# A change to a kernel

A Trainium2 kernel in raw Bass. Each change is traced through the code before it is run; then its result is given, and at the end why.

## The inputs

From the reference program:

~~~python
kernel_name = 'mk_adaln_d1_jaxref_r4_19ba95'
~~~

The reference program's inputs, by name, type and shape:

~~~text
L0_attn_u: float32 [2, 2048, 512]
L0_attn_W_in: float32 [2320, 512]
L0_attn_W_conv: float32 [1280, 1, 4]
L0_attn_b_conv: float32 [1280]
L0_attn_dt_bias: float32 [16]
L0_attn_A_log: float32 [16]
L0_attn_Dp: float32 [16]
L0_attn_norm_w: float32 [1024]
L0_attn_W_out: float32 [512, 1024]
L0_ffn_wq_gate: int32 [1408, 512]
L0_ffn_s_gate: float32 [1408]
L0_ffn_wq_up: int32 [1408, 512]
L0_ffn_s_up: float32 [1408]
L0_ffn_wq_down: int32 [512, 1408]
L0_ffn_s_down: float32 [512]
L0_c: float32 [2, 512]
L0_wmod: float32 [512, 3072]
~~~

## The kernel

This version passes the check below. Parts that the changes do not touch are left out, as marked.

~~~python
from contextlib import ExitStack
import concourse.bass as bass
from concourse import mybir
F32 = mybir.dt.float32
FR = mybir.dt.float32r
I32 = mybir.dt.int32
ALU = mybir.AluOpType
ACT = mybir.ActivationFunctionType
AX_X = mybir.AxisListType.X
P = 128
EPS = 1e-5
FLOOR = 0.25
# ... lines 13 to 16 left out
def before(n):
    return n - 1
def after(n):
    return n + 1
def wait(eng, sem, n, per, c):
    v = count(n, per, c)
    if v > 0:
        eng.wait_ge(sem, v)
# ... lines 25 to 28 left out
def column_halves(nc, out, lhsT, rhs):
    for i in (0, P // 2):
        s = slice(i, i + P // 2)
        mm = nc.tensor.matmul(out[s, :], lhsT[:, s], rhs, start=True, stop=True, tile_position=(0, i))
# ... lines 33 to 35 left out
class Setup:
    ROWS = 3
    GROUP = 32
    def __init__(self, nc, T, A, sem):
        self.nc, self.T, self.A = nc, T, A
        KD = T.D // P
        Z, X0 = T.DI - T.ZQ, T.DI + T.H
        self.c_in, self.param_in, self.row_in, self.wout_in = (
            sem(s) for s in ("c_in", "param_in", "row_in", "wout_in"))
        self.mod_in = [[sem(f"mod_in{s}_{half}") for half in range(2)] for s in range(6)]
        self.silu_c_done, self.mod_done, self.mod_read, self.cols_done, self.cols_read = (
            sem(s) for s in ("silu_c_done", "mod_done", "mod_read", "cols_done", "cols_read"))
        self.gate_step, self.spread_done, self.rows_done, self.rows_read = (
# ... lines 49 to 55 stand in the diff
        block = lambda t, k, n: t[:, 0:k * n].rearrange("p (k n) -> p k n", n=n)
        self.stage = [(block(flat(A.siluz), KD, T.ZQ + T.H), 0, KD, Z, X0),
                      (block(flat(A.raw), KD, 5 * P), 0, KD, X0, X0 + 5 * P),
                      (block(flat(A.xc[1]), KD, 5 * P), 0, KD, X0 + 5 * P, X0 + 10 * P),
                      (block(A.S[0], 2, 4 * P), 0, 2, 0, 4 * P),
# ... lines 61 to 68 left out
        self.mod_rows = [flat(A.zdt[1])[:, 0:T.D], A.XD[:, 0:T.D]]
# ... lines 70 to 77 stand in the diff
        T, A = self.T, self.A
        r = 0
        for src in (T.bconv, T.normw, T.sgate_in, T.sup_in, T.sdown):
# ... lines 81 to 88 left out
    def sync(self, sp, load_x):
        nc, T, A = self.nc, self.T, self.A
        KF = len(self.wo_stage)
# ... lines 92 to 107 left out
        for s in range(2, 6):
            if s in (2, 4):
                sp.wait_ge(self.mod_done, s - 1)
            elif s == 3:
                sp.wait_ge(self.win_low, 1)
                sp.wait_ge(self.param_turned, 1)
            else:
# ... lines 115 to 126 stand in the diff
        nc.gpsimd.memset(A.Btok[:], 0.0).then_inc(self.wide_cleared, 1)
# ... lines 128 to 147 left out
        A = self.A
# ... lines 149 to 158 left out
        nc, A = self.nc, self.A
# ... lines 160 to 169 left out
    def exp_A(self, act):
        act.wait_ge(self.row_in, 16 * self.ROWS)
        self.nc.scalar.activation(self.A.negA[:], self.A.negA[:], ACT.Exp).then_inc(self.a_done, 1)
# ... lines 173 to 191 stand in the diff
        self.nc.vector.scalar_tensor_tensor(A.Wolo[:, k, :], w, A.normw[:, k:k + 1],
                                            A.Wohi[:, k, :].bitcast(F32), ALU.mult, ALU.subtract) \
            .then_inc(self.wout_low, 1)
    def read_params(self, dve):
        nc, T, A = self.nc, self.T, self.A
# ... lines 197 to 215 left out
        nc, A = self.nc, self.A
# ... lines 217 to 241 left out
        T, A = self.T, self.A
        self.nc.vector.tensor_tensor(T.gate2c[:], T.gate2c[:], A.sdown.unsqueeze(2).broadcast_to([P, T.D // P, 2]),
                                     ALU.mult).then_inc(self.gate_step, 1)
    def tensor(self, pe, transpose_ln):
        pe.wait_ge(self.silu_c_done, 1)
        self.section(pe, 0)
        self.section(pe, 1)
        pe.wait_ge(self.const_step, 6)
        self.turn_cols(pe, 0)
        transpose_ln()
        self.turn_cols(pe, 1)
        pe.wait_ge(self.win_low, 1)
    def section(self, pe, s):
        KD = self.T.D // P
# ... lines 256 to 265 left out
        A = self.A
# ... lines 267 to 277 left out
    def turn_params(self, pe):
        T, A = self.T, self.A
# ... lines 280 to 283 left out
        for k in range(4):
            mm = self.nc.tensor.transpose(self.turned[:, r + k * m:r + (k + 1) * m], w[:, k, :], A.ident[0:m, 0:m])
        mm.then_inc(self.param_turned, 1)
    def gate_rows(self, pe):
        A = self.A
        for b in range(2):
            pe.wait_ge(self.spread_done, b + 1)
            pe.wait_ge(self.mod_read, 5 + b)
            for k in range(self.T.D // P):
                mm = self.nc.tensor.matmul(A.psum[5 + b][:, k * P:(k + 1) * P], A.gsp[b][:, k, :], A.ident[:],
                                           start=True, stop=True)
            mm.then_inc(self.rows_done, 1)
# ... lines 296 to 309 stand in the diff
    sem = lambda name: ctx.enter_context(nc.semaphore(name))
    setup = Setup(nc, T, A, sem)
    resid_in, cs_out = sem("resid_in"), sem("cs_out")
    wq_in, wq_out, widened, measured, top_step = (
        sem(s) for s in ("wq_in", "wq_out", "widened", "measured", "top_step"))
    ghi_done, glo_done = sem("ghi_done"), sem("glo_done")
    x_in, x1_out = ([sem(f"{s}{c}") for c in range(NC)] for s in ("x_in", "x1_out"))
    cs_in = [sem(f"cs_in{f}") for f in range(2)]
# ... lines 318 to 323 stand in the diff
    stats_step, normed, split, softplus_step, sums_step = (
        sem(s) for s in ("stats_step", "normed", "split", "softplus_step", "sums_step"))
    conv_even, conv_odd = sem("conv_even"), sem("conv_odd")
    tail_step, diff_done, G_masked, M_done, Xdec_done = (
        sem(s) for s in ("tail_step", "diff_done", "G_masked", "M_done", "Xdec_done"))
    yoff_read, ydiag_read, S_step = sem("yoff_read"), sem("ydiag_read"), sem("S_step")
    rstd_step, XD_done, y_summed, gate_z, gated, rs_step, out_step = (
        sem(s) for s in ("rstd_step", "XD_done", "y_summed", "gate_z", "gated", "rs_step", "out_step"))
    accs, tps = A.psum[0:2], A.psum[2:4]
    small, yoff, ydiag, state = A.psum[4:8]
    x_d, x1_d = T.x, T.x1
    hT = (A.hThi, A.hTlo)
    h32 = A.XD[:, :].rearrange("p (k t) -> p k t", k=KD)
# ... lines 337 to 375 stand in the diff
        return 4 * NC * u + k - 2 * min(u, 2) - (min(k, 2) if u < 2 else 0) - (4 if u == N - 1 else 0)
# ... lines 377 to 388 left out
# ... lines 389 to 398 stand in the diff
        return n != 0
# ... lines 400 to 410 left out
    def _(sp):
        def rows(t, b, n, c):
# ... lines 413 to 420 stand in the diff
                sp.dma_start(A.xl[c][:], rows(x_d, b, n, c) if n != N else rows(x1_d, 0, 0, c)) \
# ... lines 422 to 424 left out
        def load_wq(n, s):
            q = wq_chunk(n, s)
            wait(sp, measured, q, 1, 0)
            wait(sp, wq_out, q, 16, 0)
            sp.dma_start(A.wst[:].bitcast(I32), wq_rows(T.wq, q)).then_inc(wq_in, 16)
        def store_wq(n, s):
            q = wq_chunk(n, s)
            wait(sp, widened, q, 1, 1)
            sp.dma_start(wq_rows(T.wf, q), A.wst[:]).then_inc(wq_out, 16)
        def load_resid(u, b, c):
            if c:
                wait(sp, x1_out[0], u, 16, 16)
# ... lines 437 to 446 stand in the diff
            if n in EXTRA:
                load_wq(n, -1)
# ... lines 449 to 454 left out
                    spread_sums(sp, u, 1, f)
# ... lines 456 to 462 stand in the diff
                sp.dma_start(T.cs_d.rearrange("c h l -> (c h) l"), A.csT[:]).then_inc(cs_out, 16)
                wait(sp, cs_out, n, 16, 16)
                if n == 0:
# ... lines 466 to 477 stand in the diff
                    a_wait(sp, a_filled, n, ("z", 3), 1)
                    sp.wait_ge(wq_out, NWQ * 16)
                    ff.load_weights(sp)
# ... lines 481 to 487 stand in the diff
# ... lines 488 to 491 left out
    def _(pool):
# ... lines 493 to 501 left out
        def rstd_next(n):
            if n != N:
                rstd(after(n))
# ... lines 505 to 511 stand in the diff
            nc.gpsimd.tensor_tensor(A.XD[:].rearrange("p (h d) -> p h d", h=H),
# ... lines 513 to 532 stand in the diff
            if bef:
# ... lines 534 to 544 stand in the diff
    @block.scalar
# ... lines 546 to 552 stand in the diff
                    k = 2 * j + q
                    last = nc.scalar.activation(h32[:, k, :], ps[:, q * SC:(q + 1) * SC], ACT.Identity,
                                                bias=T.modc[:, 2 * (n == N), k, b:b + 1],
                                                scale=T.modc[:, 2 * (n == N) + 1, k, b:b + 1])
                last.then_inc(t_emptied, 1)
        def widen(n, s):
            wait(act, wq_in, wq_chunk(n, s), 16, 16)
            nc.scalar.activation(A.wst[:], A.wst[:].bitcast(I32), ACT.Copy, bias=-ZERO_POINT) \
                .then_inc(widened, 1)
        def measure(n, s):
            q = wq_chunk(n, s)
            wait(act, wq_out, q, 16, 16)
            nc.scalar.activation(A.wst[:], A.wst[:], ACT.Square, accum_out=A.wsq[:, q:q + 1]).then_inc(measured, 1)
# ... lines 566 to 568 left out
        def measure_second(n):
            if n != N - 1:
                measure(n, 1)
# ... lines 572 to 574 left out
        def widen_second(n):
            if n != N - 1:
                widen(n, 1)
# ... lines 578 to 598 left out
        def evac_zdt(n, b, c):
            ps = a_wait(act, a_filled, n, ("zdt", c), 1)
            if c == 0:
                wait(act, gated, before(n), NC, 0)
                wait(act, softplus_step, before(n), SP_STEPS, 0)
            nc.scalar.activation(A.zdt[b][:, c, :], ps[:, 0:ZQ + H], ACT.Copy).then_inc(a_emptied, 1)
        def silu_q(n, b):
            a_wait(act, a_emptied, n, ("zdt", 1), 1)
            z = A.zdt[b][:, :, 0:ZQ]
# ... lines 608 to 614 stand in the diff
                    wait_for(act, Xdec_done, Xdec_count(u, c))
# ... lines 616 to 638 stand in the diff
# ... lines 639 to 641 left out
        def exp_decay(u, c, f):
# ... lines 643 to 651 left out
            nc.scalar.activation(x, x, ACT.Exp, scale=-1.0).then_inc(decay_done, 1)
# ... lines 653 to 655 left out
        def square(u, c):
# ... lines 657 to 667 stand in the diff
# ... lines 668 to 692 left out
# ... lines 693 to 719 stand in the diff
# ... lines 720 to 751 left out
            if own:
# ... lines 753 to 755 left out
# ... lines 756 to 767 stand in the diff
# ... lines 768 to 773 left out
            if bef:
                evac_g(n, u, 1, 0)
                evac_g(n, u, 1, 1)
# ... lines 777 to 784 stand in the diff
            if nxt:
                evac_ln(after(n), 1 - b, n)
            if own:
                silu_z(n, 3)
# ... lines 789 to 796 stand in the diff
                exp_decay(n, 0, 1)
        def drain():
# ... lines 799 to 811 left out
# ... lines 812 to 830 stand in the diff
    @block.vector
    def _(dve):
# ... lines 833 to 840 left out
        def norm(n, turn_n, c):
            wait(dve, rstd_step, n, 2 * NC, 2 * c + 2)
# ... lines 843 to 849 stand in the diff
# ... lines 850 to 934 left out
        def heads(x, f):
            return x[:, f * W:(f + 1) * W].rearrange("p (h d) -> p h d", h=HH)
# ... lines 937 to 943 stand in the diff
            o = 2 * NC * H + c * H
            nc.vector.tensor_tensor(A.X[:].rearrange("p (h d) -> p h d", h=H),
                                    A.X[:].rearrange("p (h d) -> p h d", h=H),
                                    A.e3[:, o:o + H].unsqueeze(2).broadcast_to([P, H, HD]),
# ... lines 948 to 956 stand in the diff
# ... lines 957 to 989 left out
        def read_state(u, b, c, f):
# ... lines 991 to 994 left out
            if fresh(u, c):
                nc.vector.tensor_copy(s, state[:, 0:W]).then_inc(S_step, 1)
            else:
                wait_for(dve, S_step, S_count(u, 4 * c + 2))
# ... lines 999 to 1009 stand in the diff
# ... lines 1010 to 1017 left out
        def first():
# ... lines 1019 to 1087 left out
            setup.wout_lo(dve, 3)
            setup.wout_lo(dve, 4)
# ... lines 1090 to 1095 stand in the diff
            if bef:
# ... lines 1097 to 1189 left out
                stats(after(n), 1)
# ... lines 1191 to 1196 stand in the diff
            if own:
# ... lines 1198 to 1211 left out
                split_h(after(n), n, 1)
# ... lines 1213 to 1218 stand in the diff
            mask_G(u)
# ... lines 1220 to 1248 left out
            ff.hidden(dve, 0, 6)
# ... lines 1250 to 1255 stand in the diff
            ff.norm(dve, 1, 1)
# ... lines 1257 to 1263 stand in the diff
    @block.tensor
# ... lines 1265 to 1271 stand in the diff
                    for q in range(2):
                        k = 2 * j + q
                        mm = nc.tensor.transpose(ps[:, q * SC + c * P:q * SC + (c + 1) * P],
                                                 A.xl[c][:, k * P:(k + 1) * P], A.ident[:])
                mm.then_inc(t_filled, 1)
        def product(out, pairs, parts):
            last = len(pairs) * len(parts) - 1
            i = 0
            for wp, ap in parts:
                for lhs, rhs in pairs:
                    mm = nc.tensor.matmul(out, lhs(wp, ap), rhs(wp, ap), start=(i == 0), stop=(i == last))
# ... lines 1283 to 1316 left out
        def cumulate(n):
# ... lines 1318 to 1322 left out
            mm = nc.tensor.matmul(small[0:NC * H, 2 * P:3 * P], a, A.triu[:], start=True, stop=True)
# ... lines 1324 to 1329 left out
        def transpose_x(n, u, b, c):
# ... lines 1331 to 1344 stand in the diff
                return
            s = slice(c * P, (c + 1) * P)
            wait(pe, silu_done, u, MX, MX)
# ... lines 1348 to 1350 left out
            else:
                wait_for(pe, S_step, S_count(before(u), 0))
            nc.tensor.matmul(yoff[:, 0:W], A.xc[1 - b][:, MX - 1, s], A.S[1 - b][:, f * W:(f + 1) * W],
# ... lines 1354 to 1360 stand in the diff
                pe.wait_ge(setup.rows_read, 2)
            if ps is state:
# ... lines 1363 to 1368 stand in the diff
                                   A.X[:, g * HD:(g + 1) * HD])
            mm.then_inc(ydiag_done, 1)
        def states(n, u, c, f):
# ... lines 1372 to 1378 stand in the diff
                wait(pe, ydiag_read, u, 2 * NC, 2 * c + 2)
                wait_for(pe, S_step, S_count(u, 4 * c))
            nc.tensor.matmul(state[:, 0:W], A.Btok[:], A.X[:, f * W:(f + 1) * W],
# ... lines 1382 to 1411 stand in the diff
                    for k in halves[f]:
                        nc.tensor.matmul(ps[:], A.gThi[:, k, :], Wo[w][:, k, :], start=(k == 0 and w == 0), stop=False)
# ... lines 1414 to 1424 stand in the diff
            project_zdt(n, 1)
            setup.turn_params(pe)
            pe.wait_ge(setup.win_low, 2)
# ... lines 1428 to 1522 left out
        def drain(project):
            n, u, b = N, N - 1, 0
# ... lines 1525 to 1533 stand in the diff
# ... lines 1534 to 1558 left out
# ... lines 1559 to 1565 stand in the diff
    HID_GROUPS = ((0, 1), (1, 3), (3, 7), (7, 11))
    DOWN_GROUPS = ((0, 5), (5, 11))
    def __init__(self, nc, T, B, sem):
        self.nc, self.T, self.B = nc, T, B
        self.KD, self.KH = T.D // P, T.HID // P
        self.N = len(self.TURNS)
        self.NC = [size // P for _, _, size in self.TURNS]
        self.first = [sum(self.NC[:t]) for t in range(self.N + 1)]
        self.uses = [[sum(n > c for n in self.NC[:t]) for c in range(4)] for t in range(self.N + 1)]
        self.resid_in = sem("ff_resid_in")
        self.x_in, self.out_sent = ([sem(f"{s}{c}") for c in range(4)] for s in ("ff_x_in", "ff_out_sent"))
        self.t_filled, self.t_emptied = sem("ff_t_filled"), sem("ff_t_emptied")
# ... lines 1578 to 1587 left out
        self.row_banks, self.tps, self.downs = (bank[1], bank[4]), (bank[2], bank[5]), (bank[6], bank[7])
# ... lines 1589 to 1592 left out
    def hidden_tile(self, t, part, m):
        B, KH = self.B, self.KH
# ... lines 1595 to 1598 left out
        b, start, _ = self.TURNS[t]
        return tensor[b][start + c * P:start + (c + 1) * P, :]
    def load_weights(self, sp):
        T, B = self.T, self.B
# ... lines 1603 to 1617 left out
        B, T = self.B, self.T
# ... lines 1619 to 1658 left out
    def evac_ln(self, act, t, tiles):
        T, B, KD = self.T, self.B, self.KD
        b, _, size = self.TURNS[t]
# ... lines 1662 to 1668 left out
    def scalar(self, act):
        KD = self.KD
# ... lines 1671 to 1778 left out
    def tensor(self, pe, drain, last_bank_free):
        pe.wait_ge(self.flag_step, 2)
        wide = pe.value_load(self.B.flag[0:1, 0:1], min_val=0, max_val=1)
        with pe.If(wide == 0):
            self.program(pe, FR, drain, last_bank_free)
        with pe.Else():
            self.program(pe, F32, drain, last_bank_free)
# ... lines 1786 to 1833 left out
def adaln_block(nc, T):
    T.D, T.DI, T.CD, T.H, T.HD, T.S, T.HID = 512, 1024, 1280, 16, 64, 2048, 1408
    T.NIN = T.DI + T.CD + T.H
    T.SC, T.SC2 = 256, 512
    T.ZQ = 256
    KD, KI, MX, KH = T.D // P, T.DI // P, T.CD // P, T.HID // P
    NC = T.SC // P
    T.x1 = nc.dram_tensor("x1_scratch", [2, T.S, T.D], F32, kind="Internal").ap()
    T.wf = nc.dram_tensor("widened_scratch", list(T.wq.shape), F32, kind="Internal").ap()
    T.cs_d = nc.dram_tensor("sums_scratch", [NC, T.H, P], F32, kind="Internal").ap()
    with ExitStack() as outer:
        def sb(ctx, name, shape, dt=F32):
            return ctx.enter_context(nc.sbuf_tensor(name, shape, dt))
        psum = [outer.enter_context(nc.psum_tensor(f"bank{i}", [P, 512], F32)) for i in range(8)]
        T.modc = sb(outer, "modc", [P, 4, KD, 2])
        T.neg_half = sb(outer, "neg_half", [P, 1])
        T.gate2c, T.wtop = sb(outer, "gate2_cols", [P, KD, 2]), sb(outer, "wtop", [P, 1])
        T.params = sb(outer, "params", [P, MX + KI + 2 * KH + KD])
        T.sgate, T.sup = T.params[:, MX + KI:MX + KI + KH], T.params[:, MX + KI + KH:MX + KI + 2 * KH]
# ... lines 1853 to 1856 left out
        T.gate_row = [sb(outer, f"gate_row{b}", [P, T.D]) for b in range(2)]
        with ExitStack() as ctx:
            A = Tensors()
            A.psum, A.ident = psum, ident
            A.Whi, A.Wlo = sb(ctx, "W_in_high", [P, KD, T.NIN], FR), sb(ctx, "W_in_low", [P, KD, T.NIN], FR)
            A.raw = sb(ctx, "conv_in", [P, MX, 3 + T.SC])
            xc0, S0 = sb(ctx, "xBC0", [P, MX, T.SC]), sb(ctx, "state0", [P, T.DI])
            zdt0 = sb(ctx, "z_dt0", [P, NC, T.ZQ + T.H])
# ... lines 1865 to 1873 stand in the diff
            A.gate1c = sb(ctx, "gate1_cols", [P, KD, 2])
            A.gtmp = [sb(ctx, f"gate_sign{i}", [P, KD, 2]) for i in range(2)]
# ... lines 1876 to 1882 stand in the diff
            A.tail = [sb(ctx, f"conv_tail{b}", [P, MX, 3]) for b in range(2)]
            A.xc = [xc0, sb(ctx, "xBC1", [P, MX, T.SC])]
            A.siluz = sb(ctx, "silu_z", [P, NC, T.DI - T.ZQ])
            A.zdt = [zdt0, sb(ctx, "z_dt1", [P, NC, T.ZQ + T.H])]
# ... lines 1887 to 1893 left out
# ... lines 1894 to 1901 stand in the diff
# ... lines 1902 to 1935 left out
    T = Tensors()
    T.x = put("x", inputs["L0_attn_u"])
# ... lines 1938 to 1940 left out
    T.winT = put("W_inT", np.concatenate([w_in[:, :di], w_in[:, -h:], w_in[:, di:-h]], axis=1))
    T.woutT = put("W_outT", np.asarray(inputs["L0_attn_W_out"]).T)
    T.wconv = put("W_conv", inputs["L0_attn_W_conv"])
    T.bconv = put("b_conv", inputs["L0_attn_b_conv"])
    T.dtb = put("dt_bias_in", inputs["L0_attn_dt_bias"])
    T.alog = put("A_log", inputs["L0_attn_A_log"])
    T.Dp = put("Dp", inputs["L0_attn_Dp"])
    T.normw = put("norm_w", inputs["L0_attn_norm_w"])
    wq = [np.ascontiguousarray(np.asarray(inputs[f"L0_ffn_wq_{w}"]).T).reshape(-1, 512) for w in ("gate", "up", "down")]
    T.wq = put("wqT", np.concatenate(wq, axis=0))
    T.sgate_in = put("s_gate", inputs["L0_ffn_s_gate"])
    T.sup_in = put("s_up", inputs["L0_ffn_s_up"])
    T.sdown = put("s_down", inputs["L0_ffn_s_down"])
    T.cT = put("cT_in", np.asarray(inputs["L0_c"]).T)
    T.wmod = put("w_mod", inputs["L0_wmod"])
    T.out = nc.dram_tensor("out", inputs["L0_attn_u"].shape, F32, kind="ExternalOutput").ap()
# ... lines 1957 to 1959 left out
~~~

## The check

Each version is built for the chip and then run in the instruction-level simulator with its race detector on. The run must end, and the outputs must be finite and agree with the reference within bounds. A version can fail by a data race, a semaphore race, a deadlock, NaN or inf, wrong values, a read of memory that it has not written, or a refusal by the build. The simulator fills memory that was never written with NaN and refuses most reads of bytes that still belong to an earlier tile.

## Change 1, to the kernel above

~~~diff
--- before.py
+++ after.py
@@ -49,7 +49,7 @@
             sem(s) for s in ("gate_step", "spread_done", "rows_done", "rows_read"))
         self.param_turned, self.param_read = sem("param_turned"), sem("param_read")
         self.win_high, self.win_low, self.const_step = sem("win_high"), sem("win_low"), sem("const_step")
-        self.a_done, self.a_ready, self.wout_scaled = sem("a_done"), sem("a_ready"), sem("wout_scaled")
+        self.a_done, self.a_ready = sem("a_done"), sem("a_ready")
         self.wout_high, self.wout_low = sem("wout_high"), sem("wout_low")
         self.wide_cleared, self.pick_done = sem("wide_cleared"), sem("pick_done")
         flat = lambda t: t[:, :, :].rearrange("p a b -> p (a b)")
@@ -70,8 +70,7 @@
         self.wide_c = A.Btok[:].rearrange("p (k j) -> p k j", k=KD)
         self.cols = [A.psum[7][:, 2 * KD * s:2 * KD * (s + 1)].rearrange("p (k b) -> p k b", b=2) for s in range(6)]
         self.gates = {2: A.gate1c, 5: T.gate2c}
-        self.wo_stage = [A.ob[:], A.xr[:], A.S[0][:, 0:T.D], A.S[1][:, 0:T.D], A.S[1][:, T.D:2 * T.D],
-                         A.yt[:, 0:T.D], A.yt[:, T.D:2 * T.D]]
+        self.wo_stage = [A.wst[:], A.xr[:]] + [t[:, h * T.D:(h + 1) * T.D] for t in (A.S[0], A.S[1], A.yt) for h in range(2)]
         self.prow, self.wrow = flat(A.Gm)[:, 0:P], A.X[:, 0:4 * P]
         self.turned = A.psum[4]
     def load_params(self, act):
@@ -115,12 +114,9 @@
                 sp.wait_ge(self.win_low, 3)
             section(s)
         for k in range(KF):
-            if k in (2, 3):
-                sp.wait_ge(self.win_low, k + 2)
-            elif k == 5:
-                sp.wait_ge(self.win_low, len(self.stage))
+            if k in (2, 4, 6):
+                sp.wait_ge(self.win_low, k // 2 + 3)
             sp.dma_start(self.wo_stage[k], T.woutT[k * P:(k + 1) * P, :]).then_inc(self.wout_in, 16)
-        sp.dma_start(A.Wo[:], T.woutT[KF * P:, :].rearrange("(k p) n -> p k n", p=P)).then_inc(self.wout_in, 16)
     def gpsimd(self, pool, rstd):
         nc, T, A = self.nc, self.T, self.A
         step = self.const_step
@@ -173,19 +169,12 @@
     def read_gate_row(self, act, b):
         act.wait_ge(self.rows_done, b + 1)
         self.nc.scalar.activation(self.T.gate_row[b][:], self.A.psum[5 + b][:], ACT.Copy).then_inc(self.rows_read, 1)
-    def wout_hi(self, act):
-        A = self.A
-        act.wait_ge(self.wout_in, 16 * (len(self.wo_stage) + 1))
-        for k, w in enumerate(self.wo_stage):
-            self.nc.scalar.activation(A.Wohi[:, k, :], w, ACT.Identity, scale=A.normw[:, k:k + 1]) \
-                .then_inc(self.wout_high, 1)
-    def wout_scale(self, act):
-        A, KF = self.A, len(self.wo_stage)
-        act.wait_ge(self.wout_in, 16 * (KF + 1))
-        for k in range(self.T.DI // P - KF):
-            w = A.Wo[:, k, :]
-            self.nc.scalar.activation(w, w, ACT.Identity, scale=A.normw[:, KF + k:KF + k + 1]) \
-                .then_inc(self.wout_scaled, 1)
+    def wout_hi(self, act, k):
+        A, w = self.A, self.wo_stage[k]
+        if k == 0:
+            act.wait_ge(self.wout_in, 16 * len(self.wo_stage))
+        self.nc.scalar.activation(A.Wohi[:, k, :], w, ACT.Identity, scale=A.normw[:, k:k + 1]) \
+            .then_inc(self.wout_high, 1)
     def wout_lo(self, dve, k):
         A, w = self.A, self.wo_stage[k]
         dve.wait_ge(self.wout_high, k + 1)
@@ -296,14 +285,13 @@
 def mixer_stage(nc, T, A, ff, ctx):
     D, DI, H, HD = T.D, T.DI, T.H, T.HD
     KD, KI = D // P, DI // P
-    KF = KI - 1
     MX = T.CD // P
     SC, NC = T.SC, T.SC // P
     N = 2 * T.S // SC
     HH = H // 2
     W = HH * HD
     SP_STEPS = 17
-    T_USES, A_USES = 12, 18
+    T_USES, E_USES, A_USES = 12, 8, 16
     X0 = DI + H
     ZQ = T.ZQ
     Z = DI - ZQ
@@ -318,6 +306,7 @@
     cs_done, G_done = sem("cs_done"), sem("G_done")
     a_filled, a_emptied = sem("a_filled"), sem("a_emptied")
     t_filled, t_emptied = sem("t_filled"), sem("t_emptied")
+    out_filled, out_scaled = sem("out_filled"), sem("out_scaled")
     yoff_done, ydiag_done, state_done = sem("yoff_done"), sem("ydiag_done"), sem("state_done")
     silu_done, siluq_done, e3_done, edt_done, decay_done, sq_done = (
         sem(s) for s in ("silu_done", "siluq_done", "e3_done", "edt_done", "decay_done", "sq_done"))
@@ -337,39 +326,53 @@
     Win = (A.Whi, A.Wlo)
     Wo = (A.Wohi, A.Wolo)
     PARTS = ((0, 0), (0, 1), (1, 0))
-    A_ORDER = [("zdt", 0), ("zdt", 1)] + [("m", m) for m in range(9)] + [("out", 0)] + \
-              [("m", m) for m in range(9, MX)] + [("z", j) for j in range(4)] + [("out", 1)]
+    A_ORDER = [("zdt", 0), ("zdt", 1)] + [("m", m) for m in range(MX)] + [("z", j) for j in range(4)]
     T_ORDER = [("x", 0, 0), ("x", 0, 1), ("x", 0, 2), ("x", 1, 0), ("x", 1, 1), ("x", 1, 2),
                ("g", 0, 0), ("g", 0, 1), ("g", 1, 0), ("g", 1, 1), ("ln", 0), ("ln", 1)]
-    def a_slot(n, key):
-        if n == 0:
-            return [k for k in A_ORDER if k[0] != "out"].index(key), 0
-        order = A_ORDER if n != N else [k for k in A_ORDER if k[0] == "out"]
-        return order.index(key), -2
     def a_wait(eng, sem_, n, key, back):
-        r, off = a_slot(n, key)
-        wait(eng, sem_, n, A_USES, off + r + back)
-        return accs[r % 2] if n != N else state
-    def t_slot(n, key):
-        if n == -1:
-            return key[1], 0, 0
-        if n == 0:
-            return key[1], 2, 0
-        order = T_ORDER if n != N else [k for k in T_ORDER if k[0] != "ln" and k != ("x", 1, 2)]
-        return order.index(key), -8, n
-    def t_wait(eng, sem_, n, key, back):
-        r, off, m = t_slot(n, key)
-        wait(eng, sem_, m, T_USES, off + r + back)
-        return tps[(r + off) % 2 if n != N else 0]
+        r = A_ORDER.index(key)
+        wait(eng, sem_, n, A_USES, r + back)
+        return accs[r % 2]
+    def out_bank(n):
+        return ydiag if n != N else state
+    def wait_for(eng, sem_, v):
+        if v > 0:
+            eng.wait_ge(sem_, v)
+    def t_order(n):
+        return T_ORDER if n != N else [k for k in T_ORDER if k[0] != "ln" and k != ("x", 1, 2)]
+    def t_bank(n, key):
+        return tps[0] if n == N else tps[key[1] if n < 1 else T_ORDER.index(key) % 2]
+    def t_full(eng, n, key):
+        if n < 1:
+            eng.wait_ge(t_filled, 2 * (n + 1) + key[1] + 1)
+        else:
+            eng.wait_ge(t_filled, T_USES * n - 8 + t_order(n).index(key) + 1)
+        return t_bank(n, key)
+    def t_read(eng, n, key):
+        if n < 1:
+            eng.wait_ge(t_emptied, 2 * (n + 1) + key[1] + 1)
+        else:
+            eng.wait_ge(t_emptied, E_USES * n - 4 + [k for k in t_order(n) if k[0] != "g"].index(key) + 1)
+    def t_free(eng, n, key):
+        if n < 1:
+            wait_for(eng, t_emptied, 2 * n + key[1] + 1)
+            return t_bank(n, key)
+        order = t_order(n)
+        r = order.index(key) - (2 if n != N else 1)
+        if r < 0:
+            eng.wait_ge(t_emptied, E_USES * n - 4 + r + 1)
+        elif order[r][0] == "g":
+            _, c, f = order[r]
+            wait(eng, glo_done, before(n), 2 * NC, 2 * c + f + 1)
+        else:
+            t_read(eng, n, order[r])
+        return t_bank(n, key)
     def ydiag_bank(n, f):
         return state if f and n != N else ydiag
     def fresh(u, c):
         return u < 2 and c == 0
     def final(u, c):
         return u >= N - 2 and c == NC - 1
-    def wait_for(eng, sem_, v):
-        if v > 0:
-            eng.wait_ge(sem_, v)
     def yoff_count(u, k):
         return 2 * NC * u + k - 2 * min(u, 2) - (min(k, 2) if u < 2 else 0)
     def S_count(u, k):
@@ -389,10 +392,10 @@
     def has_own(n):
         return n != N
     NWQ = T.wq.shape[0] // P
-    EXTRA = (6, 11)
+    EXTRA = (4, 7, 9, 12)
     assert NWQ == 2 * N + 1
     def wq_chunk(n, s):
-        return 2 * n + s + sum(n >= e for e in EXTRA)
+        return 2 * before(n) + s + sum(n >= e for e in EXTRA)
     def wq_rows(t, q):
         return t[q * P:(q + 1) * P, :]
     def has_before(n):
@@ -413,8 +416,7 @@
             return t[b][bass.ds(start_token(n, SC) + c * P, P), :]
         def load_x(n, b):
             if n != 0:
-                r, off, m = t_slot(-1 if n == 1 else before(before(n)), ("ln", 1))
-                wait(sp, t_filled, m, T_USES, off + r + 1)
+                t_full(sp, -1 if n == 1 else before(before(n)), ("ln", 1))
             for c in range(NC):
                 if n == N:
                     sp.wait_ge(x1_out[c], 16)
@@ -437,10 +439,10 @@
             else:
                 wait(sp, x1_out[NC - 1], u, 16, 0)
             if u == 0 and c == 0:
-                sp.wait_ge(setup.wout_low, KF)
+                sp.wait_ge(setup.wout_low, KI)
             sp.dma_start(A.xr[:], rows(x_d, 1 - b, u, c)).then_inc(resid_in, 16)
         def store_x1(u, b, c):
-            wait(sp, out_step, u, 2 * NC, 2 * (c + 1))
+            wait(sp, out_step, u, NC, c + 1)
             sp.dma_start(rows(x1_d, 1 - b, u, c), A.xr[:]).then_inc(x1_out[c], 16)
         def turn(n, b):
             u = before(n)
@@ -456,7 +458,8 @@
             if n in EXTRA:
                 store_wq(n, -1)
             if has_own(n):
-                load_wq(n, 0)
+                if n != 0:
+                    load_wq(n, 0)
                 wait(sp, sums_step, n, 3, 3)
                 for f in range(2):
                     wait(sp, cs_in[f], n, 16 * NC, 0)
@@ -466,12 +469,15 @@
                     sp.wait_ge(setup.mod_done, 5)
                 for f in range(2):
                     spread_sums(sp, n, 0, f)
-                store_wq(n, 0)
+                if n != 0:
+                    store_wq(n, 0)
             if has_before(n):
                 store_x1(u, b, 0)
                 load_resid(u, b, 1)
             if has_own(n):
-                if n != N - 1:
+                if n == 0:
+                    pass
+                elif n != N - 1:
                     load_wq(n, 1)
                     store_wq(n, 1)
                 else:
@@ -481,7 +487,7 @@
             if has_before(n):
                 store_x1(u, b, 1)
             if n == N - 1:
-                t_wait(sp, t_filled, n, ("ln", 1), 1)
+                t_full(sp, n, ("ln", 1))
                 ff.load_x(sp, 1)
         turns(prologue, lambda: turn(0, 0), turn)
         turn(N, 0)
@@ -505,7 +511,7 @@
             else:
                 ff.rstd(pool, 1)
         def times_D(n, u, c):
-            t_wait(pool, t_emptied, n, ("x", c, 1), 1)
+            t_read(pool, n, ("x", c, 1))
             wait(pool, sq_done, u, NC, c)
             if c == 0:
                 wait(pool, split, n, 2 * NC, 2 * NC)
@@ -513,20 +519,12 @@
                                     A.X[:].rearrange("p (h d) -> p h d", h=H),
                                     A.Drow[:].unsqueeze(2).broadcast_to([P, H, HD]), ALU.mult).then_inc(XD_done, 1)
         def inv_rms(n, u, c):
-            if u != 0:
-                r, off = a_slot(u, ("out", c))
-                wait(pool, a_emptied, u, A_USES, off + r + 1)
+            wait(pool, out_scaled, u, NC, c + 1 - NC)
             wait(pool, sq_done, u, NC, c + 1)
             nc.gpsimd.tensor_scalar(A.rs[:, c:c + 1], A.ssq[:, c:c + 1], 1.0 / DI, EPS, ALU.mult, ALU.add) \
                 .then_inc(rs_step, 1)
             wait(pool, rs_step, u, 2 * NC, 2 * c + 1)
             nc.gpsimd.tensor_tensor(A.rs[:, c:c + 1], A.rs[:, c:c + 1], T.neg_half[:], ALU.pow).then_inc(rs_step, 1)
-        def residual(n, u, b, c):
-            a_wait(pool, a_emptied, n, ("out", c), 1)
-            nc.gpsimd.tensor_tensor(A.ob[:], A.ob[:], T.gate_row[1 - b][:], ALU.mult).then_inc(out_step, 1)
-            wait(pool, out_step, u, 2 * NC, 2 * c + 1)
-            wait(pool, resid_in, u, NC * 16, (c + 1) * 16)
-            nc.gpsimd.tensor_tensor(A.xr[:], A.ob[:], A.xr[:], ALU.add).then_inc(out_step, 1)
         def turn(n, b):
             u = before(n)
             own, bef, nxt = has_own(n), has_before(n), has_next(n)
@@ -534,11 +532,9 @@
                 times_D(n, u, 0)
                 times_D(n, u, 1)
                 inv_rms(n, u, 0)
-                residual(n, u, b, 0)
             rstd_next(n)
             if bef:
                 inv_rms(n, u, 1)
-                residual(n, u, b, 1)
         turns(lambda: setup.gpsimd(pool, lambda: rstd(0)), lambda: turn(0, 0), turn)
         turn(N, 0)
         ff.gpsimd(pool)
@@ -546,7 +542,7 @@
     def _(act):
         def evac_ln(n, b, turn_n):
             for j in range(2):
-                ps = t_wait(act, t_filled, turn_n, ("ln", j), 1)
+                ps = t_full(act, turn_n, ("ln", j))
                 if j == 0 and turn_n != -1:
                     wait(act, sq_done, before(turn_n), NC, NC)
                 for q in range(2):
@@ -608,7 +604,7 @@
             nc.scalar.activation(z, z, ACT.Silu).then_inc(siluq_done, 1)
         def evac_x(n, u, c):
             for f in range(2):
-                ps = t_wait(act, t_filled, n, ("x", c, f), 1)
+                ps = t_full(act, n, ("x", c, f))
                 if f == 0:
                     wait(act, ydiag_done, u, 2 * NC, 2 * c)
                     wait_for(act, state_done, state_count(u, 2 * c))
@@ -616,23 +612,17 @@
                     wait(act, XD_done, u, NC, c)
                 nc.scalar.activation(A.X[:, f * W:(f + 1) * W], ps[:, 0:W], ACT.Copy).then_inc(t_emptied, 1)
         def evac_B(n, u, c):
-            ps = t_wait(act, t_filled, n, ("x", c, 2), 1)
+            ps = t_full(act, n, ("x", c, 2))
             wait_for(act, state_done, state_count(u, 2 * c))
             nc.scalar.activation(A.Btok[:], ps[:, 0:P], ACT.Copy).then_inc(t_emptied, 1)
         def evac_g(n, u, c, f):
-            ps = t_wait(act, t_filled, n, ("g", c, f), 1)
+            ps = t_full(act, n, ("g", c, f))
             if f == 0 and c:
-                a_wait(act, a_filled, n, ("out", 0), 1)
-            elif f == 0 and u != 0:
-                a_wait(act, a_filled, u, ("out", 1), 1)
-            k = min(4 * f + 4, KF)
-            nc.scalar.activation(A.gThi[:, 4 * f:k, :].rearrange("p k t -> p (k t)"), ps[:, 0:(k - 4 * f) * P],
-                                 ACT.Copy).then_inc(ghi_done, 1)
-        def evac_g_last(n, u, c):
-            ps = t_wait(act, t_filled, n, ("g", c, 1), 1)
-            wait(act, glo_done, u, 2 * NC, 2 * c + 2)
-            nc.scalar.activation(A.gT[:, :, :].rearrange("p k t -> p (k t)"), ps[:, (KF - 4) * P:W], ACT.Copy) \
-                .then_inc(t_emptied, 2)
+                wait(act, out_filled, u, NC, 1)
+            elif f == 0:
+                wait(act, out_filled, u, NC, 0)
+            nc.scalar.activation(A.gThi[:, 4 * f:4 * f + 4, :].rearrange("p k t -> p (k t)"), ps[:, 0:W], ACT.Copy) \
+                .then_inc(ghi_done, 1)
         def exp_sums(u):
             wait(act, sums_step, u, 3, 3)
             wait_for(act, S_step, S_count(u, 0))
@@ -657,11 +647,6 @@
             wait(act, gated, u, NC, c + 1)
             wait(act, rs_step, u, 2 * NC, 2 * c + 2 - 2 * NC)
             nc.scalar.activation(A.XD[:], A.yt[:], ACT.Square, accum_out=A.ssq[:, c:c + 1]).then_inc(sq_done, 1)
-        def scale_out(n, u, c):
-            ps = a_wait(act, a_filled, n, ("out", c), 1)
-            wait(act, rs_step, u, 2 * NC, 2 * c + 2)
-            wait(act, out_step, u, 2 * NC, 2 * c)
-            nc.scalar.activation(A.ob[:], ps[:], ACT.Identity, scale=A.rs[:, c:c + 1]).then_inc(a_emptied, 1)
         def first():
             n, b = 0, 0
             setup.exp_A(act)
@@ -693,27 +678,29 @@
             silu_tile(n, b, 5)
             evac_tile(n, b, 8)
             setup.read_mod(act, 5)
-            widen(n, 0)
             evac_tile(n, b, 9)
             silu_tile(n, b, 6)
-            setup.wout_hi(act)
+            setup.wout_hi(act, 0)
+            setup.wout_hi(act, 1)
+            setup.wout_hi(act, 2)
+            setup.wout_hi(act, 3)
+            setup.wout_hi(act, 4)
+            setup.wout_hi(act, 5)
+            setup.wout_hi(act, 6)
+            setup.wout_hi(act, 7)
             silu_tile(n, b, 7)
             silu_z(n, 0)
             silu_z(n, 1)
-            measure(n, 0)
             evac_ln(after(n), 1 - b, n)
             silu_tile(n, b, 8)
             setup.read_gate_row(act, 0)
             setup.read_gate_row(act, 1)
-            widen_second(n)
             silu_tile(n, b, 9)
             silu_z(n, 2)
-            setup.wout_scale(act)
             silu_z(n, 3)
             exp_decay(n, 0, 0)
             exp_decay(n, 0, 1)
             exp_sums(n)
-            measure_second(n)
         def turn(n, b):
             u = before(n)
             own, bef, nxt = has_own(n), has_before(n), has_next(n)
@@ -756,12 +743,8 @@
                 measure_extra(n)
                 silu_q(n, b)
                 evac_tile(n, b, 8)
-            if bef:
-                evac_g_last(n, u, 0)
             if own:
                 widen(n, 0)
-            if bef:
-                scale_out(n, u, 0)
             if own:
                 evac_tile(n, b, 9)
                 measure(n, 0)
@@ -777,8 +760,6 @@
                 square(u, 1)
             if own:
                 silu_tile(n, b, 7)
-            if bef:
-                evac_g_last(n, u, 1)
             if own:
                 widen_second(n)
                 silu_z(n, 2)
@@ -789,8 +770,6 @@
                 silu_tile(n, b, 8)
                 silu_tile(n, b, 9)
                 exp_decay(n, 0, 0)
-            if bef:
-                scale_out(n, u, 1)
             if own:
                 measure_second(n)
                 exp_sums(n)
@@ -812,19 +791,15 @@
             exp_decay(u, 1, 1)
             evac_g(n, u, 0, 1)
             ff.silu_gate(act, 0, 4)
-            evac_g_last(n, u, 0)
             ff.silu_gate(act, 0, 5)
             ff.silu_gate(act, 0, 6)
             ff.silu_gate(act, 0, 7)
             ff.silu_gate(act, 0, 8)
             evac_g(n, u, 1, 0)
-            scale_out(n, u, 0)
             evac_g(n, u, 1, 1)
             ff.silu_gate(act, 0, 9)
-            evac_g_last(n, u, 1)
             square(u, 1)
             ff.silu_gate(act, 0, 10)
-            scale_out(n, u, 1)
         turns(lambda: setup.scalar(act, lambda: evac_ln(0, 0, -1)), first, turn)
         drain()
         ff.scalar(act)
@@ -843,7 +818,7 @@
             nc.vector.tensor_scalar(A.xl[c][:], A.xl[c][:], A.mv[c][:, 0:1], A.rstd[:, c:c + 1],
                                     ALU.subtract, ALU.mult).then_inc(normed, 1)
         def split_h(n, turn_n, c):
-            t_wait(dve, t_emptied, turn_n, ("ln", 1), 1)
+            t_read(dve, turn_n, ("ln", 1))
             if turn_n != -1:
                 a_wait(dve, a_filled, turn_n, ("z", 3), 1)
             wait(dve, split, n, 2 * NC, 2 * c)
@@ -937,7 +912,7 @@
         def decay_X(n, u, c):
             if final(u, c):
                 return
-            t_wait(dve, t_emptied, n, ("x", c, 1), 1)
+            t_read(dve, n, ("x", c, 1))
             wait(dve, e3_done, u, 1, 1)
             wait(dve, ydiag_done, u, 2 * NC, 2 * c + 2)
             wait(dve, XD_done, u, NC, c + 1)
@@ -948,9 +923,9 @@
                                     ALU.mult).then_inc(Xdec_done, 1)
         def free_y(n, u, c):
             if c:
-                t_wait(dve, t_filled, n, ("g", 0, 1), 1)
+                t_full(dve, n, ("g", 0, 1))
             elif u != 0:
-                t_wait(dve, t_filled, u, ("g", 1, 1), 1)
+                t_full(dve, u, ("g", 1, 1))
             wait(dve, sq_done, u, NC, c)
         def read_yoff(n, u, b, c, f):
             if fresh(u, c):
@@ -999,11 +974,19 @@
                 nc.vector.tensor_tensor(s, state[:, 0:W], s, ALU.add).then_inc(S_step, 1)
         def low_g(n, u, c, f):
             wait(dve, ghi_done, u, 2 * NC, 2 * c + f + 1)
-            ps = t_wait(dve, t_filled, n, ("g", c, f), 1)
-            k = min(4 * f + 4, KF)
-            nc.vector.tensor_tensor(A.gTlo[:, 4 * f:k, :].rearrange("p k t -> p (k t)"), ps[:, 0:(k - 4 * f) * P],
-                                    A.gThi[:, 4 * f:k, :].rearrange("p k t -> p (k t)").bitcast(F32),
+            ps = t_full(dve, n, ("g", c, f))
+            nc.vector.tensor_tensor(A.gTlo[:, 4 * f:4 * f + 4, :].rearrange("p k t -> p (k t)"), ps[:, 0:W],
+                                    A.gThi[:, 4 * f:4 * f + 4, :].rearrange("p k t -> p (k t)").bitcast(F32),
                                     ALU.subtract).then_inc(glo_done, 1)
+        def residual(n, u, b, c):
+            ps = out_bank(n)
+            wait(dve, out_filled, u, NC, c + 1)
+            wait(dve, rs_step, u, 2 * NC, 2 * c + 2)
+            nc.vector.scalar_tensor_tensor(ps[:], ps[:], A.rs[:, c:c + 1], T.gate_row[1 - b][:], ALU.mult, ALU.mult) \
+                .then_inc(out_scaled, 1)
+            wait(dve, out_scaled, u, NC, c + 1)
+            wait(dve, resid_in, u, NC * 16, (c + 1) * 16)
+            nc.vector.tensor_tensor(A.xr[:], ps[:], A.xr[:], ALU.add).then_inc(out_step, 1)
         def top_square(n):
             if n == N - 1:
                 wait(dve, measured, NWQ, 1, 0)
@@ -1090,6 +1073,7 @@
             setup.wout_lo(dve, 5)
             split_h(after(n), n, 1)
             setup.wout_lo(dve, 6)
+            setup.wout_lo(dve, 7)
         def turn(n, b):
             u = before(n)
             own, bef, nxt = has_own(n), has_before(n), has_next(n)
@@ -1191,6 +1175,8 @@
             if bef:
                 low_g(n, u, 1, 0)
                 low_g(n, u, 1, 1)
+            if bef:
+                residual(n, u, b, 0)
             if nxt:
                 norm(after(n), n, 0)
                 norm(after(n), n, 1)
@@ -1213,6 +1199,8 @@
             if bef:
                 read_state(u, b, 1, 0)
                 read_state(u, b, 1, 1)
+            if bef:
+                residual(n, u, b, 1)
         def drain():
             n, u, b = N, N - 1, 0
             decay_S(u, b, 0, 0)
@@ -1250,6 +1238,7 @@
             ff.hidden(dve, 0, 7)
             low_g(n, u, 1, 0)
             low_g(n, u, 1, 1)
+            residual(n, u, b, 0)
             ff.hidden(dve, 0, 8)
             ff.norm(dve, 1, 0)
             ff.stats(dve, 1, 1)
@@ -1257,7 +1246,7 @@
             ff.hidden(dve, 0, 9)
             ff.hidden(dve, 0, 10)
             decay_S(u, b, 1, 1)
-            wait(dve, out_step, N, 2 * NC, 0)
+            residual(n, u, b, 1)
         turns(prologue, first, turn)
         drain()
         ff.vector(dve)
@@ -1265,7 +1254,7 @@
     def _(pe):
         def transpose_ln(n, turn_n):
             for j in range(2):
-                ps = t_wait(pe, t_emptied, turn_n, ("ln", j), -1)
+                ps = t_free(pe, turn_n, ("ln", j))
                 for c in range(NC):
                     if j == 0:
                         wait(pe, normed, n, NC, c + 1)
@@ -1331,14 +1320,14 @@
             s = slice(c * P, (c + 1) * P)
             for f in range(2):
                 wait(pe, silu_done, u, MX, 4 * f + 4)
-                ps = t_wait(pe, t_emptied, n, ("x", c, f), -(n != N))
+                ps = t_free(pe, n, ("x", c, f))
                 for q in range(4):
                     mm = nc.tensor.transpose(ps[:, q * P:(q + 1) * P], A.xc[1 - b][:, 4 * f + q, s], A.ident[:])
                 mm.then_inc(t_filled, 1)
         def transpose_B(n, u, b, c):
             s = slice(c * P, (c + 1) * P)
             wait(pe, silu_done, u, MX, MX - 1)
-            ps = t_wait(pe, t_emptied, n, ("x", c, 2), -(n != N))
+            ps = t_free(pe, n, ("x", c, 2))
             nc.tensor.transpose(ps[:, 0:P], A.xc[1 - b][:, MX - 2, s], A.ident[:]).then_inc(t_filled, 1)
         def y_off(u, b, c, f):
             if fresh(u, c):
@@ -1354,7 +1343,7 @@
                              start=True, stop=True).then_inc(yoff_done, 1)
         def y_diag(n, u, c, f):
             wait(pe, M_done, u, 2 * NC, 2 * c + f + 1)
-            t_wait(pe, t_emptied, n, ("x", c, f), 1)
+            t_read(pe, n, ("x", c, f))
             ps = ydiag_bank(n, f)
             if u == 0 and c == 0 and f == 0:
                 pe.wait_ge(setup.gate_step, 8)
@@ -1363,6 +1352,8 @@
                 wait_for(pe, S_step, S_count(u, 4 * c))
             else:
                 wait(pe, ydiag_read, u, 2 * NC, 2 * c + f)
+                if c == 0:
+                    wait(pe, out_step, u, NC, 0)
             for h in range(HH):
                 g = f * HH + h
                 mm = column_halves(nc, ps[:, h * HD:(h + 1) * HD], A.L[f][:, h, :],
@@ -1372,7 +1363,7 @@
             if final(u, c):
                 return
             wait_for(pe, Xdec_done, Xdec_count(u, c + 1))
-            t_wait(pe, t_emptied, n, ("x", c, 2), 1)
+            t_read(pe, n, ("x", c, 2))
             if f:
                 wait_for(pe, S_step, S_count(u, 4 * c + 3))
             else:
@@ -1382,30 +1373,24 @@
                              start=True, stop=True).then_inc(state_done, 1)
         def transpose_g(n, u, c, f):
             wait(pe, gated, u, NC, c + 1)
-            if n != N:
-                ps = t_wait(pe, t_emptied, n, ("g", c, f), -1)
-            elif f == 0:
-                ps = t_wait(pe, t_emptied, n, ("g", c, 0), 0)
-            else:
-                ps = tps[0]
-                wait(pe, glo_done, u, 2 * NC, 2 * c + 1)
+            ps = t_free(pe, n, ("g", c, f))
             for q in range(4):
                 k = 4 * f + q
                 mm = nc.tensor.transpose(ps[:, q * P:(q + 1) * P], A.yt[:, k * P:(k + 1) * P], A.ident[:])
             mm.then_inc(t_filled, 1)
         def project_out(n, u, c):
+            ps = out_bank(n)
             wait(pe, ghi_done, u, 2 * NC, 2 * c + 1)
             if n == 1:
-                pe.wait_ge(setup.wout_scaled, KI - KF)
-                pe.wait_ge(setup.wout_low, KF)
-            if n != N:
-                ps = a_wait(pe, a_emptied, n, ("out", c), -1)
-            elif c == 0:
+                pe.wait_ge(setup.wout_low, KI)
+            if c:
+                wait(pe, out_step, u, NC, 1)
+            elif n != N:
+                wait(pe, ydiag_read, u, 2 * NC, 2 * NC)
+            else:
                 wait_for(pe, S_step, S_count(u, 4))
-                ps = state
-            else:
-                ps = a_wait(pe, a_emptied, n, ("out", c), 0)
-            halves = (range(0, 4), range(4, KF))
+                wait(pe, ydiag_read, u, 2 * NC, 2)
+            halves = (range(0, 4), range(4, KI))
             for f in range(2):
                 wait(pe, ghi_done, u, 2 * NC, 2 * c + f + 1)
                 for w in range(2):
@@ -1414,11 +1399,8 @@
             for f in range(2):
                 wait(pe, glo_done, u, 2 * NC, 2 * c + f + 1)
                 for k in halves[f]:
-                    nc.tensor.matmul(ps[:], A.gTlo[:, k, :], A.Wohi[:, k, :], start=False, stop=False)
-            t_wait(pe, t_emptied, n, ("g", c, 1), 1)
-            for k in range(KI - KF):
-                mm = nc.tensor.matmul(ps[:], A.gT[:, k, :], A.Wo[:, k, :], start=False, stop=(k == KI - KF - 1))
-            mm.then_inc(a_filled, 1)
+                    mm = nc.tensor.matmul(ps[:], A.gTlo[:, k, :], A.Wohi[:, k, :], start=False, stop=(k == KI - 1))
+            mm.then_inc(out_filled, 1)
         def first():
             n, b = 0, 0
             project_zdt(n, 0)
@@ -1525,9 +1507,9 @@
             scores_G(n, u, b)
             y_off(u, b, 0, 0)
             wait(pe, split, N, 2 * NC, 2 * NC)
-            wait(pe, a_emptied, N, A_USES, -3)
+            wait(pe, a_emptied, N, A_USES, -1)
             project(0, 0)
-            wait(pe, a_emptied, N, A_USES, -2)
+            wait(pe, a_emptied, N, A_USES, 0)
             wait(pe, G_masked, u, 1, 1)
             ff.rows(pe)
             transpose_x(n, u, b, 0)
@@ -1559,7 +1541,7 @@
             project_out(n, u, 1)
             project(0, 10)
         turns(lambda: setup.tensor(pe, lambda: transpose_ln(0, -1)), first, turn)
-        ff.tensor(pe, drain, lambda: wait(pe, a_emptied, N, A_USES, 0))
+        ff.tensor(pe, drain, lambda: wait(pe, out_step, N, NC, 0))
 class FeedForward:
     TURNS = [(0, 0, 256), (0, 256, 256)] + \
             [(b, t, 512) for t in range(0, 2048, 512) for b in (1, 0) if (b, t) != (0, 0)]
@@ -1865,9 +1847,7 @@
             A.xl = [sb(ctx, f"x_tile{c}", [P, T.D]) for c in range(NC)]
             A.wst = sb(ctx, "wq_rows", [P, 512])
             A.triu, A.ones = sb(ctx, "triu", [P, P]), sb(ctx, "ones", [P, P])
-            KF = KI - 1
-            A.Wohi, A.Wolo = (sb(ctx, s, [P, KF, T.D], FR) for s in ("W_out_high", "W_out_low"))
-            A.Wo = sb(ctx, "W_out", [P, KI - KF, T.D])
+            A.Wohi, A.Wolo = (sb(ctx, s, [P, KI, T.D], FR) for s in ("W_out_high", "W_out_low"))
             A.cT, A.pick = sb(ctx, "cT", [P, KD, 2]), sb(ctx, "pick", [P, 2])
             A.wconv, A.bconv = sb(ctx, "wconv", [P, MX, 4]), T.params[:, 0:MX]
             A.normw, A.sdown = T.params[:, MX:MX + KI], T.params[:, MX + KI + 2 * KH:MX + KI + 2 * KH + KD]
@@ -1876,7 +1856,6 @@
             A.wsq = sb(ctx, "wq_squares", [P, T.wq.shape[0] // P])
             A.dtb, A.negA, A.Drow = sb(ctx, "dt_bias", [P, T.H]), sb(ctx, "negA", [P, T.H]), sb(ctx, "Drow", [P, T.H])
             A.xr = sb(ctx, "x_resid", [P, T.D])
-            A.ob = sb(ctx, "branch", [P, T.D])
             A.bst = [sb(ctx, f"bn_stats{c}", [P, 6]) for c in range(NC)]
             A.mv = [sb(ctx, f"mean_var{c}", [P, 2]) for c in range(NC)]
             A.rstd, A.rs, A.ssq = (sb(ctx, s, [P, NC]) for s in ("rstd", "inv_rms", "square_sum"))
@@ -1894,8 +1873,7 @@
             A.X, A.XD = sb(ctx, "X", [P, T.DI]), sb(ctx, "X_D", [P, T.DI])
             A.Btok = sb(ctx, "B_rows", [P, P])
             A.yt = sb(ctx, "y", [P, T.DI])
-            A.gThi, A.gTlo = (sb(ctx, s, [P, KF, P], FR) for s in ("gT_high", "gT_low"))
-            A.gT = sb(ctx, "gT", [P, KI - KF, P])
+            A.gThi, A.gTlo = (sb(ctx, s, [P, KI, P], FR) for s in ("gT_high", "gT_low"))
             A.S = [S0, sb(ctx, "state1", [P, T.DI])]
             A.gsp = [A.X[:, b * T.D:(b + 1) * T.D].rearrange("p (k j) -> p k j", k=KD) for b in range(2)]
             A.hThi, A.hTlo = sb(ctx, "h_high", [P, KD, T.SC], FR), sb(ctx, "h_low", [P, KD, T.SC], FR)
~~~

### Trace

1. The hunks, in order.
- Setup drops `wout_scaled`. `wo_stage` becomes eight slices: `wst`, `xr`, then both halves of `S[0]`, `S[1]` and `yt`. The `win_low` waits move to k=2, 4 and 6, and the separate `A.Wo` load goes.
- `wout_hi` becomes a call per k, and `wout_scale` goes.
- `A_USES` becomes 16, `E_USES = 8` appears, and new semaphores are `out_filled` and `out_scaled`. `a_wait` is rewritten and `t_wait` splits into `t_full`, `t_read` and `t_free`.
- `EXTRA` and `wq_chunk` change, and turn 0 handles no wq chunk.
- Pool loses `residual` and ACT loses `scale_out` and `evac_g_last`. DVE gains `residual`, working in a PSUM bank.
- PE `project_out` uses `ydiag` (bank 6), or `state` (bank 7) at N, over eight split chunks. `y_diag` gains an `out_step` wait.
- `Wohi`, `Wolo`, `gThi` and `gTlo` grow, and `Wo`, `ob` and `gT` go.

2. Staging. k=2, 4 and 6 wait for `win_low` 4, 5 and 6. The old code waited for 4 before `S[0]`, 5 before `S[1]` and `len(self.stage)` before `yt`. The stage list is partly left out. The old bounds match the new ones if its length is 6. With NIN=2320 the printed entries cover columns 768 to 2320, and `S[0]` covers two k rows of 0:512. The other two k rows and 512:768 fit two more entries, which supports six. Eight DMAs raise `wout_in` to 128, and `wout_hi(act, 0)` waits for exactly 128. Only the full total is used, as the Trainium skill's DMA page requires.

3. Is `wst` overwritten while it still holds W_out? `load_wq(1, 0)` has q=0, so its waits on `measured` and `wq_out` vanish. A guard is `sp.wait_ge(setup.wout_low, KI)` in `load_resid(0, b, 0)`. That call is in left-out lines, but `store_x1(u, b, 0)` needs it. The lines from the extra `store_wq` through `store_x1` are printed without it, so it belongs before `load_wq(n, 0)` on the SP queue. `wout_lo(dve, 7)` supplies count 8, and each `wout_lo` follows its `wout_high`. This closes.

4. Wq chunks, N=16, NWQ=33. n=1 gives 0 and 1; n=3 gives 4 and 5. n=4 gives 6-1+1=6 for the extra, then 7 and 8. n=6 gives 11 and 12 and n=7's extra is 12-1+2=13. n=12's extra is 22-1+4=25, after n=11's 23 and 24. n=15 gives 28+4=32, the last. The totals of `wq_in`, `widened`, `wq_out` and `measured` stay contiguous, and turn 0's SP and ACT calls are removed together.

5. Acc banks. 2+10+4=16 uses a turn, even, so `accs[r % 2]` alternates across turns. At r, the PE wait pattern with back=-1 asks for the use two earlier. In the drain, 16*16-1=255 covers z2 in bank 0 and 256 covers z3 in bank 1. The key order on ACT remains after removal of `scale_out`.

6. Transpose banks. `t_filled` is 2+2, then 12 a turn; 12n-8 at n=1 is 4. `t_emptied` is 2+2, then six x and two ln evacuations; 8n-4 at n=1 is also 4.
- `t_free(1, ("x",0,0))` waits for 3, the turn-0 ln0 evacuation of `tps[0]`; the next waits for 4.
- g00 has r=4, hence x(1,1), and g10 has r=6, hence glo 1. ln0 and ln1 wait for glo 3 and 4.
- `low_g` waits for `ghi_done`, so glo covers both readers.
- At N the order has nine entries in one bank and r is index minus one: x10 waits for x02, g00 for x11, g01 for glo 1.
The counts close for first, middle and last turns.

7. DVE `residual`. The first instruction has one tensor from PSUM (`ps`), one SBUF scalar and an SBUF row, and writes fp32 to PSUM. The second reads `ps` and `xr` and writes SBUF. Both respect the Trainium skill's PSUM page: at most one PSUM tensor input and 4-byte writes. The same-engine dependency is covered by `wait(dve, out_scaled, u, NC, c + 1)`. `gate_row` is covered through PE's `rows_read` wait in `y_diag` and then `out_filled`.

8. Bank 6 reuse. `project_out(n,u,0)` waits for all four `ydiag_read` of u. c=1 waits for `out_step` 2u+1, and the next turn's `y_diag` waits for 2u of its own u, thus both residuals. At N, bank 7 is taken after `S_count(u, 4)`, and `last_bank_free` waits for 32. No collision remains in the printed paths.

9. Can the wait for four `ydiag_read` deadlock? It needs `y_diag(n,u,1,1)` issued earlier on PE, and its DVE reads must not need work behind `project_out(0)`. PE's turn body is left out and unchanged. `T_ORDER` places the x transposes of c=1 before g00, which fits an early `y_diag(1)`. `free_y` for c=1 needs g01 filled, which precedes `project_out(0)`. The actual position cannot be settled from printed lines, so this is a remaining exposure.

10. Other cycles. `residual(0)` follows `low_g(1, *)`, which already needed `out_filled` 2u+1 through `evac_g`. It needs `inv_rms(0)`, before `rstd_next` on Pool. SP then stores and loads the second residual row. `residual(1)` follows `inv_rms(1)`; in the drain Pool first runs `ff.rstd(pool, 1)`, whose DVE statistics precede `residual(1)`. This closes. `inv_rms` waits for `out_scaled` 2u-1 and 2u, protecting `rs`.

11. Product buffers. `evac_g(c=0)` waits for 2u outputs and c=1 for 2u+1, so `gThi` is not overwritten early; `gTlo` follows ghi. The matmul group starts at k=0, w=0 and stops at k=7. Every chunk gets hi*hi, hi*lo and lo*hi, so precision is not lowered noticeably.

12. Space. Per partition: Wohi and Wolo +4096, Wo -2048, ob -2048, gThi and gTlo +1024, gT -512. Net is +512 bytes. Many allocations are left out, so the total cannot be formed. The shift cancels after `ob`, and early buffers such as `raw`, `xBC0` and `state0` do not move.

13. Weighing. No printed step yields a fault. The riskiest new access is `project_out` writing bank 6, closed by `wait(pe, ydiag_read, u, 2 * NC, 2 * NC)` and `y_diag`'s `out_step` wait. Residual risks are the hidden PE order, as a deadlock, and then 512 bytes of space. The forecast is a pass.

Verdict before the run: it passes the check (chance of passing: 77 in 100).

### Result

The version passed the check.

## Why change 1 passed

A near version deadlocked:

~~~text
DeadlockException: Deadlock detected!
simulate(): machine quiescent with 41 timeline(s) still parked — deadlock:
  core 0 I-10680: parked on SemWait { wait: SyncWait { sync_type: semaphore, id: 193, ant_name: Some("a_emptied"), wait_mode: sem_ge_imm, wait_value: Some(12), wait_reg: None }, receive_overhead_ns: 29 }
  core 0 I-1632: parked on SemWait { wait: SyncWait { sync_type: semaphore, id: 177, ant_name: Some("wq_in"), wait_mode: sem_ge_imm, wait_value: Some(16), wait_reg: None }, receive_overhead_ns: 8 }
~~~

From that version to this one:

~~~diff
--- before.py
+++ after.py
@@ -393,8 +393,8 @@
         return n != N
     NWQ = T.wq.shape[0] // P
-    EXTRA = (6, 11)
+    EXTRA = (4, 7, 9, 12)
     assert NWQ == 2 * N + 1
     def wq_chunk(n, s):
-        return 2 * n + s + sum(n >= e for e in EXTRA)
+        return 2 * before(n) + s + sum(n >= e for e in EXTRA)
     def wq_rows(t, q):
         return t[q * P:(q + 1) * P, :]
@@ -470,13 +470,13 @@
                 for f in range(2):
                     spread_sums(sp, n, 0, f)
-                if n == 0:
-                    sp.wait_ge(setup.wout_low, 1)
-                    load_wq(n, 0)
-                store_wq(n, 0)
+                if n != 0:
+                    store_wq(n, 0)
             if has_before(n):
                 store_x1(u, b, 0)
                 load_resid(u, b, 1)
             if has_own(n):
-                if n != N - 1:
+                if n == 0:
+                    pass
+                elif n != N - 1:
                     load_wq(n, 1)
                     store_wq(n, 1)
@@ -679,5 +679,4 @@
             evac_tile(n, b, 8)
             setup.read_mod(act, 5)
-            widen(n, 0)
             evac_tile(n, b, 9)
             silu_tile(n, b, 6)
@@ -693,10 +692,8 @@
             silu_z(n, 0)
             silu_z(n, 1)
-            measure(n, 0)
             evac_ln(after(n), 1 - b, n)
             silu_tile(n, b, 8)
             setup.read_gate_row(act, 0)
             setup.read_gate_row(act, 1)
-            widen_second(n)
             silu_tile(n, b, 9)
             silu_z(n, 2)
@@ -705,5 +702,4 @@
             exp_decay(n, 0, 1)
             exp_sums(n)
-            measure_second(n)
         def turn(n, b):
             u = before(n)
~~~

The riskiest point is `wst`, which is now `wo_stage[0]` as well as the buffer for wq chunks. A wq load must follow the last read of the W_out rows staged in `wst`, and ACT must not wait for that load before making its own read of them.

The near version broke the second condition. On SP, turn 0 waited for `setup.wout_low` 1 before `load_wq(n, 0)`. That count needs `wout_lo(dve, 0)`, which waits for `wout_high` 1. Only `wout_hi(act, 0)` gives it, but `widen(n, 0)` stood ahead of it on ACT's in-order stream and waited for `wq_in` 16. The message's I-1632 is parked on exactly that value. `a_emptied` 12 is the evacuation of `("m", 9)`: two zdt uses plus ten m uses. `evac_tile(n, b, 9)` followed `widen(n, 0)`, so I-10680, likely on PE, is a consequence.

This version has neither call in turn 0. `2 * before(n)` moves chunk 0 to turn 1, and four extra turns bring the total to 33. The load is likely kept behind the staging reads by `sp.wait_ge(setup.wout_low, KI)` in `load_resid`, whose call is not printed. ACT issues all eight `wout_hi` in `first`, before any `widen`. The deciding rule comes from the code: a wait must not precede, on its own stream, the work that leads to its increment.

The trace in hindsight. The forecast was right. Steps 3 and 4 decided it: step 3 put the chunk load behind `wout_low` 8, and step 4 recounted the 33 chunks and noted that the turn-0 calls are "removed together". Neither traced the loop from `widen` through `wq_in`, `wout_low` and `wout_high` back to ACT, which is what the removal prevents.

The counts 255 and 256, `t_emptied` 3 and 4, chunk 32 and +512 bytes recount correctly.

Step 2 inferred six stage entries, step 3 the place of the `load_resid` call, and step 9 the PE order, all from left-out lines. The pass settles the deadlock doubt of step 9 and the space doubt of step 12 for this check; it settles nothing about the chip.

To carry over. When a staging buffer becomes shared with another stream of loads, check both that the load waits for the last staged read and that no engine waits for the load ahead of its own staged read.
